# A change to a kernel

A Trainium2 kernel in raw Bass. Each change is traced through the code before it is run; then its result is given, and at the end why.

## The inputs

From the reference program:

~~~python
kernel_name = 'mk_seq_postln_d2_jaxref_r2_342a64'
~~~

The reference program's inputs, by name, type and shape:

~~~text
L0_attn_x: float32 [8, 1024, 512]
L0_attn_Wq: float32 [512, 128]
L0_attn_bq: float32 [128]
L0_attn_Wk: float32 [512, 128]
L0_attn_bk: float32 [128]
L0_attn_Wv: float32 [512, 128]
L0_attn_bv: float32 [128]
L0_attn_Wa: float32 [512, 1]
L0_attn_ba: float32 [1]
L0_attn_Wb: float32 [512, 1]
L0_attn_bb: float32 [1]
L0_attn_Wg: float32 [512, 128]
L0_attn_bg: float32 [128]
L0_attn_Wo: float32 [128, 512]
L0_attn_bo: float32 [512]
L0_ffn_qweights: int32 [6, 512, 512]
L0_ffn_scales: float32 [6, 512, 32]
L0_ffn_biases: float32 [6, 512]
L0_ffn_lora_a: float32 [6, 32, 512]
L0_ffn_lora_b: float32 [6, 512, 32]
L0_ffn_ln_gamma: float32 [3, 512]
L0_ffn_ln_beta: float32 [3, 512]
L1_attn_Wq: float32 [512, 512]
L1_attn_Wkv: float32 [512, 128]
L1_attn_Wk: float32 [128, 512]
L1_attn_Wv: float32 [128, 0]
L1_attn_Wo: float32 [512, 512]
L1_attn_q_g: float32 [32]
L1_attn_k_g: float32 [32]
L1_ffn_U1: float32 [512, 128]
L1_ffn_V1: float32 [128, 2048]
L1_ffn_b1: float32 [2048]
L1_ffn_U2: float32 [2048, 128]
L1_ffn_V2: float32 [128, 512]
L1_ffn_b2: float32 [512]
~~~

## The kernel

This version passes the check below. Parts that the changes do not touch are left out, as marked.

~~~python
import math
from contextlib import ExitStack
import concourse.bass as bass
from concourse import mybir
F32 = mybir.dt.float32
F32R = mybir.dt.float32r
I32 = mybir.dt.int32
U8 = mybir.dt.uint8
ALU = mybir.AluOpType
ACT = mybir.ActivationFunctionType
P = 128
LN_EPS = 1e-5
LO_ROW = 32
def wait(eng, sem, value):
    if isinstance(value, int) and value <= 0:
        return
    eng.wait_ge(sem, value)
# ... lines 18 to 39 left out
class KeptInSbuf:
    def __init__(self, nc, w, shape):
        batches, _, dim = shape
# ... lines 43 to 65 left out
def delta_rule_and_weights(nc, x, w, consts, masks, x1, q, kept):
# ... lines 67 to 69 left out
    GB = 4
    GROUPS = batches // GB
    CHUNKS = steps // P
    LEVELS = P.bit_length() - 1
# ... lines 74 to 86 left out
    with nc.cleanup_on_exit(), ExitStack() as ctx:
# ... lines 88 to 101 left out
        both, kvab_tile = [P, 2, GB, P], [P, GB, KV]
        gate, khat, kvab, DT, A, qkA, qkT, XZ, S, x_in, x_res = ([None] * GROUPS for _ in range(11))
        gate[0], khat[0], kvab[0], DT[0], qkA[0] = lay(W_at[0], [
# ... lines 105 to 107 left out
        qkT[0], XZ[0], S[0], A[0], diag = lay(W_at[1], [
            ("qkT0", both, F32), ("XZ0", four_slots, F32), ("S0", [P, GB, 2, P], F32), ("A0", wide_tile, F32), ("diag", wide_tile, F32)], W_at[2])
        *L, MnT, M_both, Z_both, mask_both, zeros = lay(W_at[2], [(f"L{i}", [P, PAIRS, P], F32) for i in range(1, LEVELS)] + [
            ("MnT", wide_tile, F32), ("M_both", [P, PAIRS, P], F32), ("Z_both", [P, PAIRS, P], F32), ("mask_both", [P, LEVELS, P], F32), ("zeros", [P, P], F32)], W_at[3])
# ... lines 112 to 114 left out
        w_lo, xT_hi, xT_lo, A[1], DT[1], UT = lay(W_at[4], [
            ("w_lo", [P, KT, COLS], F32R), ("xT_hi", [P, GB, KT, P], F32R), ("xT_lo", [P, GB, KT, P], F32R), ("A1", wide_tile, F32), ("DT1", wide_tile, F32),
            ("UT", wide_tile, F32)], W_at[6])
        mask, wo_st, sq = lay(kept.b_all_at, [("mask", [P, LEVELS, P], I32), ("wo_st", [P, dim], F32), ("sq", [P, P], F32)], kept.x_in_at)
        gate[1], khat[1], kvab[1], PT, S[1] = lay(kept.x_in_at, [
            ("gate1", wide_tile, F32), ("khat1", wide_tile, F32), ("kvab1", kvab_tile, F32), ("PT", wide_tile, F32), ("S1", [P, GB, 2, P], F32)], kept.free_at)
        (w_st, x_in[0], x_in[1], w_hi, qkT[1], XZ[1], bR, wU, qkA[1], og, ogT_hi, ogT_lo, z, x_res[0], x_res[1], wo_hi, wo_lo,
         scale, ss, ss_floor, rn, ab, stats, mv, veps, rstd, minus_half, eps, b_qg, minus_mean, shift, nought) = lay(kept.free_at, [
            ("w_st", [P, KT, COLS], F32), ("x_in0", [P, GB, dim], F32), ("x_in1", [P, GB, dim], F32), ("w_hi", [P, KT, COLS], F32R),
            ("qkT1", both, F32), ("XZ1", four_slots, F32), ("bR", wide_tile, F32), ("wU", wide_tile, F32), ("qkA1", both, F32),
# ... lines 125 to 127 left out
            ("ss", column, F32), ("ss_floor", column, F32), ("rn", column, F32), ("ab", [P, GB, 2], F32),
            ("stats", [P, GB, 6], F32), ("mv", [P, GB, 2], F32), ("veps", column, F32), ("rstd", column, F32),
# ... lines 130 to 132 left out
        ident = ident4[:, 0, :]
        level_L, = lay(at_of["wo_st"], [("level_L", [P, PAIRS, P], F32)], at_of["sq"])
# ... lines 135 to 153 left out
        pair = [p[:, :].rearrange("p (s z n) -> p s z n", s=2, z=2) for p in p_pair]
        pair4 = [p[:, :].rearrange("p (s n) -> p s n", s=GB) for p in p_pair]
# ... lines 156 to 165 left out
        def inverse_T(g, s):
            return state(g, s // 2)[:, X_B if s % 2 else Z_A, :]
# ... lines 168 to 175 left out
        Y_ps_of = [p_wide[:, 0:P], p_tr[1][:, 0:P]]
        X_ps_of = [p[:, 0:P] for p in p_pair]
        last_ps_of = [p[:, 0:P].rearrange("p (y n) -> p y n", y=2) for p in p_pair]
        kT_halves = [p[:, 0:2 * P].rearrange("p (s n) -> p s n", s=2) for p in p_tr]
        decay_halves = [p[:, 0:2 * P].rearrange("p (s n) -> p s n", s=2) for p in (p_wide, p_pj[1])]
        p_q, p_g = p_pj
# ... lines 182 to 188 stand in the diff
        prep_names = """scale_in unit_done small_in b_all_in lb_in la_early_in la_late_in x_first lb_hi_done lb_lo_done la_hi_done la_lo_done lbT_ps lbT_done
            dequant_done rows_used wT_ps W_hi_done W_lo_done""".split()
        w_ = {n: sem(f"weights_{n}") for n in prep_names}
        q_in = [sem(f"weights_q_in{l}") for l in range(QLAYERS)]
        x_in_dma = [sem(f"x_in_dma{g}") for g in range(GROUPS)]
        x_res_dma = [sem(f"x_res_dma{g}") for g in range(GROUPS)]
# ... lines 195 to 199 left out
        def state_used(c):
            return not isinstance(c, int) or c < CHUNKS - 1
        def rows(dram, c, g):
            return dram[g * GB:(g + 1) * GB, bass.ds(c * P, P), :].rearrange("b p d -> p b d")
        def order(text):
            pieces = []
            for word in text.split():
                what, *i = word.rstrip("'").split(".")
                i = tuple(int(v) for v in i)
# ... lines 209 to 216 stand in the diff
            Y.2.0 T.2.0 Y.2.1 T.2.1 attn.0.2' X.2.0 X.2.1 z.0' attn.1.0'
            Y.3.0 T.3.0 Y.3.1 T.3.1 attn.1.1' X.3.0 X.3.1 stats.0' attn.1.2'
            Y.4.0 T.4.0 Y.4.1 T.4.1 attn.2.0' X.4.0 X.4.1 z.1' attn.2.1'
            Y.5.0 T.5.0 Y.5.1 T.5.1 attn.2.2' X.5.0 X.5.1 z.2' stats.1' attn.3.0'
            Y.6.0 T.6.0 Y.6.1 T.6.1 attn.3.1' attn.3.2' inverse.0 inverse.1 z.3'""")
        def dequants(*tiles):
# ... lines 223 to 228 left out
        ORDER_PREVIOUS = with_more({
            ("norm", 1, 2): [("unit", 0, 0)] + dequants((0, 0)),
            ("norm", 3, 2): dequants((0, 1)),
            ("kh", 0, 0): dequants((0, 2), (0, 3))})
        ORDER_LAST = with_more({
            ("norm", 1, 2): dequants((1, 0)),
            ("norm", 3, 2): dequants((1, 1)),
            ("kh", 0, 0): dequants((1, 2), (1, 3)),
            ("X", (1, 1), 0): dequants((2, 0)),
            ("X", (2, 0), 0): [("la_hi", 0, 0)],
            ("X", (2, 1), 0): dequants((2, 1)),
            ("X", (3, 0), 0): [("la_hi", 1, 0)],
            ("stats", 0, 1): [("la_lo", 0, 0), ("lb_hi", 0, 0), ("lb_hi", 1, 0)],
            ("X", (4, 0), 0): dequants((2, 2)) + [("lb_hi", 2, 0), ("lb_lo", 0, 0)],
            ("z", 1, 1): [("norm", 0, 1), ("la_lo", 1, 0), ("la_hi", 2, 0)],
            ("X", (5, 0), 0): dequants((2, 3)) + [("la_hi", 3, 0)],
            ("stats", 1, 1): dequants((3, 0)) + [("la_lo", 2, 0)],
            ("inverse", 0, 0): [("la_lo", 3, 0), ("norm", 1, 1), ("KS", 0, 0)]})
        def tail(text):
            units = ((CHUNKS - 1, 1), (CHUNKS - 1, 0))
            order = []
            for word in text.split():
                what, *i = word.rstrip("'").split(".")
                i = tuple(int(v) for v in i)
# ... lines 253 to 259 stand in the diff
            tile.4.0 dequant.5.0 low.4.0 tile.4.1 dequant.5.1 low.4.1 tile.4.2 dequant.5.2 low.4.2 tile.4.3 dequant.5.3 low.4.3
            tile.5.0 low.5.0 tile.5.1 low.5.1 tile.5.2 low.5.2 tile.5.3 low.5.3 whole_banks""")
        RING = [piece[:2] for piece in TAIL if piece[0] in ("lbT", "tile")]
        EARLY_PIECES = len([piece for piece in TAIL[:TAIL.index(("ogT", 0, (CHUNKS - 1, 1)))] if piece[0] in ("lbT", "tile")])
        EARLY_BANKS = (p_tr[0], p_tr[1], p_pj[0], p_pj[1])
        LATE_BANKS = (p_tr[0], p_tr[1], p_wide, p_pair[0])
        RING_BANK = [EARLY_BANKS[n % 4] if n < EARLY_PIECES else LATE_BANKS[(n - EARLY_PIECES) % 4] for n in range(len(RING))]
        def ring_bank(*piece):
            return RING_BANK[RING.index(piece)]
        def ring_read(eng, bank, pieces):
            for n in reversed(range(pieces)):
                if RING_BANK[n] is bank:
                    what, i = RING[n]
                    if what == "lbT":
# ... lines 274 to 278 left out
        def ring_free(eng, *piece):
            n = RING.index(piece)
            bank = RING_BANK[n]
            if not ring_read(eng, bank, n):
                if bank is p_wide:
                    eng.wait_ge(s_["PT_done"], GROUPS * CHUNKS)
                elif bank is p_pair[0]:
                    eng.wait_ge(s_["inverse_done"], 2 * GROUPS * CHUNKS)
# ... lines 287 to 290 left out
        def run(eng, pieces):
            def preparation(*rounds, order=ORDER):
                for what, i, behind in order:
                    if what in pieces and behind < len(rounds):
                        pieces[what](*rounds[behind], i)
            preparation((0, 0))
            preparation((0, 1), (0, 0))
            with eng.Fori(1, CHUNKS - 1) as c:
                preparation((c, 0), (c - 1, 1), (c - 1, 0))
                preparation((c, 1), (c, 0), (c - 1, 1))
            preparation((CHUNKS - 1, 0), (CHUNKS - 2, 1), (CHUNKS - 2, 0), order=ORDER_PREVIOUS)
            preparation((CHUNKS - 1, 1), (CHUNKS - 1, 0), (CHUNKS - 2, 1), order=ORDER_LAST)
            for what, i, unit in TAIL:
                if what in pieces:
                    pieces[what](*unit, i)
        @block.sync
        def _(sp):
# ... lines 308 to 319 left out
            def store(c, g):
                for s in range(GB):
                    wait(sp, s_["x1_done"], GB * (GROUPS * c + g) + s + 1)
                    sp.dma_start(rows(x1, c, g)[:, s, :], z[:, s, :]).then_inc(x1_out[s], 16)
            def load(c, g):
                wait(sp, s_["xT_ps"], GB * (GROUPS * c + g - 1))
# ... lines 326 to 357 left out
            sp.wait_ge(s_["inverse_ps"], 2 * GROUPS * CHUNKS)
            for i, l in enumerate(kept.BIAS_LAYERS):
                sp.dma_start(kept.b_all[:, i, :], q["biases"][l:l + 1, :].to_broadcast([P, dim])).then_inc(w_["b_all_in"], 16)
            sp.wait_ge(s_["PT_ps"], GROUPS * CHUNKS)
# ... lines 362 to 379 left out
        def _(pool):
# ... lines 381 to 389 left out
            def root(c, g, h):
# ... lines 391 to 394 left out
            def identity(c, g, h):
                n = GROUPS * c + g
                if h == 0:
                    if not isinstance(n, int) or n > 1:
                        wait_apart(pool, s_["Y_ps"], 2 * (LEVELS - 1) * (n - 1), (s_["filled"], FILLED))
                    for h in range(PAIRS):
                        nc.gpsimd.tensor_copy(state(g, h)[:, X_A:X_B + 1, :], ident4[:, 0:2, :]).then_inc(s_["x_ident"], 1)
            def diag_(c, g, h):
# ... lines 403 to 405 left out
                nc.gpsimd.tensor_tensor(diag[:, half, :], ident4[:, half, :], ab[:, half, 1:2].to_broadcast([P, 2, P]), ALU.mult).then_inc(s_["diag_done"], 1)
            def part(c, g, i):
                if i == 2:
                    pool.wait_ge(s_["M_both_done"], 2 * (GROUPS * c + g) + 2)
                nc.gpsimd.tensor_tensor(M_part[i][:, :, :], M_both[:, :, :], mask_both[:, i, :].unsqueeze(1).to_broadcast([P, PAIRS, P]),
                                        ALU.mult).then_inc(s_["M_part_done"], 1)
            def kA(c, g, _):
# ... lines 413 to 415 left out
                nc.gpsimd.tensor_tensor(qkA[g][:, 1, :, :], qkT[g][:, 1, :, :], A[g][:, :, :], ALU.mult).then_inc(s_["kA_done"], 1)
            def qA(c, g, _):
# ... lines 418 to 420 left out
                nc.gpsimd.tensor_tensor(qkA[g][:, 0, :, :], qkT[g][:, 0, :, :], A[g][:, :, :], ALU.mult).then_inc(s_["qA_done"], 1)
            def ogT(c, g, _):
# ... lines 423 to 434 left out
            def residual(s):
                def piece(c, g, _):
# ... lines 437 to 441 left out
            def lb_lo(c, g, _):
# ... lines 443 to 452 left out
            run(pool, {"KS": residual(0), "U": residual(1), "PT": residual(2), "S": residual(3), "xT": identity, "root": root, "diag": diag_, "part": part, "kA": kA, "qA": qA, "ogT": ogT, "stats": stats_,
                       "lb_lo": lb_lo, "la_lo": la_lo})
        @block.scalar
        def _(act):
# ... lines 457 to 471 left out
            nc.scalar.activation(w_hi[:, :, :], w_st[:, :, :], ACT.Copy).then_inc(s_["w_hi_done"], 1)
            nc.scalar.activation(wo_hi[:, :], wo_st[:, :], ACT.Copy).then_inc(s_["w_hi_done"], 1)
            act.wait_ge(s_["b_in"], B_IN)
            act.wait_ge(s_["bank_written"], 2)
            def seed(c, g, s):
                n = GROUPS * c + g
                if s < 2:
                    wait(act, z_done[2 + s], n - 1)
                else:
                    act.wait_ge(s_["kv_done"], GB * n + s - 1)
                nc.scalar.activation(p_pj[s % 2][:, 0:KV], b_kvab[:, :], ACT.Copy).then_inc(s_["seeded"], 1)
            def xT(c, g, s):
                act.wait_ge(s_["xT_ps"], GB * (GROUPS * c + g) + s + 1)
                nc.scalar.activation(xT_hi[:, s, :, :], tr4[s % 2], ACT.Copy).then_inc(s_["xT_hi_done"], 1)
                seed(c, g, s)
            def square(c, g, s):
                n = GROUPS * c + g
                act.wait_ge(s_["kv_ps"], GB * n + s + 1)
                wait(act, s_["sq_done"], GB * n + s)
                nc.scalar.activation(sq[:, :], p_pj[s % 2][:, K_OF], ACT.Square,
                                     accum_out=ss[:, s:s + 1]).then_inc(s_["sq_done"], 1)
            def copy_(c, g, s):
                nc.scalar.activation(kvab[g][:, s, :], p_pj[s % 2][:, 0:KV], ACT.Copy).then_inc(s_["kv_done"], 1)
            def ab_(c, g, h):
# ... lines 496 to 498 left out
                nc.scalar.activation(ab[:, half, :], kvab[g][:, half, AB_OF], ACT.Sigmoid).then_inc(s_["ab_done"], 1)
            def q_out(c, g, _):
                act.wait_ge(s_["q_ps"], GROUPS * c + g + 1)
                nc.scalar.activation(qkT[g][:, 0, :, :], p_q[:, :].rearrange("p (s n) -> p s n", s=GB), ACT.Identity, bias=b_qg[:, 0:1]).then_inc(s_["q_done"], 1)
            def g_out(c, g, _):
                act.wait_ge(s_["g_ps"], GROUPS * c + g + 1)
                nc.scalar.activation(gate[g][:, :, :], p_g[:, :].rearrange("p (s n) -> p s n", s=GB), ACT.Sigmoid, bias=b_qg[:, 1:2]).then_inc(s_["g_done"], 1)
# ... lines 506 to 511 stand in the diff
            def ogT(c, g, _):
                act.wait_ge(s_["og_done"], GROUPS * c + g + 1)
                nc.scalar.activation(ogT_hi[:, :, :], og[:, :, :], ACT.Copy).then_inc(s_["ogT_hi_done"], 1)
            def T(c, g, at):
                i, h = at
                act.wait_ge(s_["Z_ps"], 2 * ((LEVELS - 1) * (GROUPS * c + g) + i - 1) + h + 1)
                if i < LEVELS - 1:
                    nc.scalar.activation(in_two(Z_both[:, h, :], i), T_ps_of(h, i), ACT.Copy).then_inc(s_["Z_done"], 1)
                else:
                    nc.scalar.activation(state(g, h)[:, Z_B:Z_A + 1, :], kk_halves[h], ACT.Copy).then_inc(s_["Z_done"], 1)
            def Y(c, g, at):
                i, h = at
                if i > 1:
                    act.wait_ge(s_["Y_ps"], 2 * ((LEVELS - 1) * (GROUPS * c + g) + i - 1) + h + 1)
                    nc.scalar.activation(L[i][:, h, :], Y_ps_of[h], ACT.Copy).then_inc(s_["L_done"], 1)
            def norm(c, g, s):
# ... lines 528 to 530 left out
            def lb_hi(c, g, i):
                act.wait_ge(w_["lb_in"], 16)
                part = slice(2 * KT * i, 2 * KT * (i + 1))
                nc.scalar.activation(lb3[:, part, 0:2, :], lb[:, part, :].unsqueeze(2).to_broadcast([P, 2 * KT, 2, RANK]), ACT.Copy).then_inc(w_["lb_hi_done"], 1)
            def la_hi(c, g, l):
                act.wait_ge(w_["la_early_in" if l < EARLY else "la_late_in"], 48)
                nc.scalar.activation(of_layer(la_early, la_late, l), of_layer(la_st_early, la_st_late, l), ACT.Copy).then_inc(w_["la_hi_done"], 1)
            def lbT_(c, g, l):
                act.wait_ge(w_["lbT_ps"], l + 1)
                nc.scalar.activation(of_layer(lbT_early, lbT_late, l), ring_bank("lbT", l)[0:STACK, :], ACT.Copy).then_inc(w_["lbT_done"], 1)
            def tile(c, g, i):
# ... lines 542 to 548 stand in the diff
            dve.wait_ge(s_["w_hi_done"], 2)
            nc.vector.tensor_tensor(w_lo[:, :, :], w_st[:, :, :], as_f32(w_hi[:, :, :]), ALU.subtract).then_inc(s_["w_lo_done"], 1)
            nc.vector.tensor_tensor(wo_lo[:, :], wo_st[:, :], as_f32(wo_hi[:, :]), ALU.subtract).then_inc(s_["w_lo_done"], 1)
            settled = (s_["filled"], FILLED)
            dve.wait_ge(*settled)
            def xT(c, g, s):
                dve.wait_ge(s_["xT_hi_done"], GB * (GROUPS * c + g) + s + 1)
                nc.vector.tensor_tensor(xT_lo[:, s, :, :], tr4[s % 2], as_f32(xT_hi[:, s, :, :]),
                                        ALU.subtract).then_inc(s_["xT_lo_done"], 1)
            def root(c, g, h):
                n = GROUPS * c + g
                half = slice(2 * h, 2 * h + 2)
                if isinstance(c, int) and (c, g, h) == (0, 0, 0):
                    dve.wait_ge(s_["mask_in"], 16)
                    nc.vector.tensor_copy(mask_f32[:, :, :], mask[:, :, :]).then_inc(s_["mask_f32_done"], 1)
                dve.wait_ge(s_["sq_done"], GB * n + 2 * h + 2)
                nc.vector.tensor_scalar(ss_floor[:, half], ss[:, half], 1e-24, None, ALU.max).then_inc(s_["floor_done"], 1)
            def decay(c, g, h):
# ... lines 567 to 569 left out
                for s in (2 * h, 2 * h + 1):
                    nc.vector.tensor_tensor_scan(DT[g][:, s, :], decay_halves[h][:, s % 2, :], diag[:, s, :], 0.0, ALU.mult, ALU.add).then_inc(s_["DT_done"], 1)
            def A_(c, g, h):
                for s in (2 * h, 2 * h + 1):
                    nc.vector.tensor_tensor_scan(A[g][:, s, :], decay_halves[h][:, s % 2, :], zeros[:, :], 1.0, ALU.mult, ALU.add).then_inc(s_["A_done"], 1)
            def kh(c, g, h):
# ... lines 576 to 579 left out
                nc.vector.tensor_tensor(khat[g][:, half, :], kvab[g][:, half, K_OF], rn[:, half].unsqueeze(2).to_broadcast([P, 2, P]), ALU.mult).then_inc(s_["khat_done"], 1)
            def MnT_(c, g, h):
# ... lines 582 to 584 left out
                if isinstance(c, int) and (c, g, h) == (0, 0, 0):
                    dve.wait_ge(s_["mask_f32_done"], 1)
                    dve.wait_ge(s_["mask_ps"], 1)
                    nc.vector.tensor_tensor(mask_both[:, 0:4, :], mask_f32[:, 0:4, :], pair4[0], ALU.add)
                    nc.vector.tensor_tensor(mask_both[:, 4:, :], mask_f32[:, 4:, :], pair4[1][:, 0:LEVELS - 4, :], ALU.add).then_inc(s_["mask_done"], 1)
                if h == 0:
                    dve.wait_ge(s_["x_ident"], PAIRS * n + PAIRS)
                dve.wait_ge(s_["DT_done"], GB * n + 2 * h + 2)
                nc.vector.scalar_tensor_tensor(MnT[:, two, :], kk_halves[h], -1.0, DT[g][:, two, :], ALU.mult, ALU.mult).then_inc(s_["MnT_done"], 1)
            mask_bits = mask_both[:, :, :].bitcast(I32)
            def X0(c, g, h):
                n = GROUPS * c + g
                if isinstance(c, int) and (c, g, h) == (0, 0, 0):
                    dve.wait_ge(s_["mask_done"], 1)
                    dve.wait_ge(s_["w_ident"], 1)
                wait_apart(dve, s_["MnT_done"], 2 * n + h + 1, settled)
                nc.vector.copy_predicated(every_second(state(g, h)[:, X_B, :], 1), every_second(mask_bits[:, 0, :], 1), every_second(MnT[:, 2 * h + 1, :], 1))
# ... lines 602 to 604 left out
                nc.vector.tensor_tensor(M_both[:, h, :], X_ps_of[h], MnT[:, 2 * h, :], ALU.add).then_inc(s_["M_both_done"], 1)
            def Y(c, g, at):
# ... lines 607 to 609 left out
                wait_apart(dve, s_["Y_ps"], 2 * ((LEVELS - 1) * (GROUPS * c + g) + i - 1) + h + 1, settled)
                nc.vector.copy_predicated(L[i][:, h, :], mask_bits[:, i, :], Y_ps_of[h]).then_inc(s_["L_done"], 1)
            def X(c, g, at):
                i, h = at
                dve.wait_ge(s_["X_ps"], 2 * ((LEVELS - 2) * (GROUPS * c + g) + i - 1) + h + 1)
                nc.vector.tensor_tensor(X_of(g, h, i), in_two(X_ps_of[h], i), X_of(g, h, i), ALU.add).then_inc(s_["X_done"], 1)
            def inverse(c, g, h):
                n = GROUPS * c + g
                dve.wait_ge(s_["inverse_ps"], 2 * n + h + 1)
                dve.wait_ge(s_["Z_done"], 2 * (LEVELS - 1) * n + 2 * (LEVELS - 2) + h + 1)
                both = state(g, h)[:, X_B::2, P // 2:]
                nc.vector.tensor_tensor(both, last_ps_of[h], both, ALU.add).then_inc(s_["inverse_done"], 1)
            def KS(c, g, _):
# ... lines 623 to 629 stand in the diff
                nc.vector.tensor_tensor(wU[:, :, :], pair4[0], DT[g][:, :, P - 1:P].to_broadcast([P, GB, P]), ALU.mult).then_inc(s_["wU_done"], 1)
            def PT_(c, g, _):
                dve.wait_ge(s_["PT_ps"], GROUPS * c + g + 1)
                nc.vector.tensor_tensor(PT[:, :, :], wide, DT[g][:, :, :], ALU.mult).then_inc(s_["PT_done"], 1)
            def O(c, g, _):
                n = GROUPS * c + g
                dve.wait_ge(s_["O_ps"], n + 1)
                nc.vector.tensor_tensor(og[:, :, :], small, gate[g][:, :, :], ALU.mult).then_inc(s_["og_done"], 1)
            def new_S(c, g, h):
                if not state_used(c):
                    return
# ... lines 641 to 647 stand in the diff
                if s == 0:
                    dve.wait_ge(s_["res_done"], GB * n + GB)
                wait(dve, x1_out[s], 16 * n)
                dve.wait_ge(attn_ps[s], n + 1)
                nc.vector.tensor_tensor(z[:, s, :], p_pj[s % 2][:, :], x_res[g][:, s, :], ALU.add).then_inc(z_done[s], 1)
            def stats_(c, g, s):
                n = GROUPS * c + g
                dve.wait_ge(z_done[s], n + 1)
                nc.vector.bn_stats(stats[:, s, :], z[:, s, :]).then_inc(s_["stats_done"], 1)
                wait_apart(dve, s_["stats_done"], GB * n + s + 1, settled)
                nc.vector.bn_aggr(mv[:, s, :], stats[:, s, :]).then_inc(s_["mv_done"], 1)
            def unit_(c, g, _):
# ... lines 660 to 662 left out
            def dequant(c, g, i):
                l, k = i
                dve.wait_ge(q_in[l], 16)
                tile = rows_of[l % 4][:, k, :].rearrange("p (g n) -> p g n", g=QGROUPS)
                nc.vector.scalar_tensor_tensor(tile, tile.bitcast(I32), QUANT_STEP, scale[:, l, k, :].unsqueeze(2).to_broadcast([P, QGROUPS, dim // QGROUPS]),
                                               ALU.subtract, ALU.mult).then_inc(w_["dequant_done"], 1)
            def low(c, g, i):
# ... lines 670 to 676 stand in the diff
            pe.wait_ge(s_["consts_in"], 16)
            pe.wait_ge(s_["filled"], FILLED)
            mm = nc.tensor.matmul
            for i in range(2):
                mm(p_pj[i][:, :], ident, ident4[:, :, :].rearrange("p s n -> p (s n)"), start=True, stop=True).then_inc(s_["bank_written"], 1)
            def xT(c, g, s):
                n = GROUPS * c + g
# ... lines 684 to 687 left out
                for k in range(KT):
                    last = nc.tensor.transpose(tr4[s % 2][:, k, :], x_in[g][:, s, k * P:(k + 1) * P], ident)
                last.then_inc(s_["xT_ps"], 1)
            def kv(c, g, s):
# ... lines 692 to 697 left out
                for k in range(KT):
                    mm(out, xT_hi[:, s, k, :], w_hi[:, k, cols], start=False, stop=False, skip_group_check=True)
                    mm(out, xT_hi[:, s, k, :], w_lo[:, k, cols], start=False, stop=False, skip_group_check=True)
                pe.wait_ge(s_["xT_lo_done"], GB * n + s + 1)
                for k in range(KT):
                    last = mm(out, xT_lo[:, s, k, :], w_hi[:, k, cols], start=False, stop=k == KT - 1, skip_group_check=True)
                last.then_inc(s_["kv_ps"], 1)
            def columns_product(out, cols, k, part):
                weights, moving = ((w_hi, xT_hi), (w_lo, xT_hi), (w_hi, xT_lo))[part]
                return mm(out[:, :], weights[:, k, cols], moving[:, :, k, :], start=k == part == 0, stop=k == KT - 1 and part == 2)
# ... lines 708 to 723 left out
            def decay(c, g, h):
                n = GROUPS * c + g
                if h == 0:
                    wait(pe, s_["PT_done"], n)
# ... lines 728 to 730 left out
                for s in (2 * h, 2 * h + 1):
                    last = nc.tensor.transpose(decay_halves[h][:, s % 2, :], ab[:, s, 0:1].to_broadcast([P, P]), ident)
                last.then_inc(s_["decay_ps"], 1)
            def kT(c, g, h):
                n = GROUPS * c + g
                if isinstance(c, int) and (c, g, h) == (0, 0, 0):
                    pe.wait_ge(s_["mask_f32_done"], 1)
                    for i in range(LEVELS):
                        last = nc.tensor.transpose(pair4[i // 4][:, i % 4, :], mask_f32[:, i, :], ident)
                    last.then_inc(s_["mask_ps"], 1)
                pe.wait_ge(s_["khat_done"], 2 * n + h + 1)
                for s in (2 * h, 2 * h + 1):
                    last = nc.tensor.transpose(kT_halves[h][:, s % 2, :], khat[g][:, s, :], ident)
                last.then_inc(s_["kT_ps"], 1)
            def kk(c, g, h):
                n = GROUPS * c + g
                pe.wait_ge(s_["kT_done"], 2 * n + h + 1)
                if h == 0:
                    wait(pe, s_["og_done"], n)
                for s in (2 * h, 2 * h + 1):
                    last = mm(kk_halves[h][:, s % 2, :], qkT[g][:, 1, s, :], qkT[g][:, 1, s, :], start=True, stop=True)
                last.then_inc(s_["kk_ps"], 1)
            def M(c, g, h):
                n = GROUPS * c + g
                pe.wait_ge(s_["MnT_done"], 2 * n + h + 1)
                if h == 0:
                    pe.wait_ge(s_["A_done"], GB * n + 2)
                    wait(pe, s_["S_done"], min(GB * n, STATES) if isinstance(n, int) else GB * n)
                    if isinstance(n, int) and n > 0:
                        pe.wait_ge(s_["UT_done"], n)
                    if isinstance(n, int) and n == 0:
                        pe.wait_ge(s_["mask_done"], 1)
                nc.tensor.transpose(Y_ps_of[h], MnT[:, 2 * h, :], ident)
                nc.tensor.transpose(X_ps_of[h], MnT[:, 2 * h + 1, :], ident).then_inc(s_["M_ps"], 1)
            def x_made(n, i, h):
                if i == 1:
                    pe.wait_ge(s_["W0_done"], 2 * n + h + 1)
                else:
                    pe.wait_ge(s_["X_done"], 2 * ((LEVELS - 2) * n + i - 2) + h + 1)
            def T(c, g, at):
                i, h = at
                x_made(GROUPS * c + g, i, h)
                nc.tensor.transpose(kk_halves[h][:, 0, :], state(g, h)[:, X_B, :], ident)
                nc.tensor.transpose(kk_halves[h][:, 1, :], state(g, h)[:, X_A, :], ident).then_inc(s_["Z_ps"], 1)
            def Y(c, g, at):
# ... lines 776 to 778 left out
                if i == 1:
                    pe.wait_ge(s_["M_both_done"], 2 * n + h + 1)
                else:
                    pe.wait_ge(s_["M_part_done"], (LEVELS - 2) * n + i - 1)
                stationary = M_both if i == 1 else M_part[i]
                mm(in_two(Y_ps_of[h], i), stationary[:, h, :], X_of(g, h, i), start=True, stop=True).then_inc(s_["Y_ps"], 1)
            def X(c, g, at):
                i, h = at
                e = 2 * ((LEVELS - 1) * (GROUPS * c + g) + i - 1) + h + 1
                pe.wait_ge(s_["Z_done"], e)
                pe.wait_ge(s_["L_done"], e)
                mm(X_ps_of[h], Z_both[:, h, :], L[i][:, h, :], start=True, stop=True).then_inc(s_["X_ps"], 1)
            def inverse(c, g, h):
                i = LEVELS - 1
                e = 2 * ((LEVELS - 1) * (GROUPS * c + g) + i - 1) + h + 1
                pe.wait_ge(s_["Z_done"], e)
                pe.wait_ge(s_["L_done"], e)
                mm(last_ps_of[h][:, 0, :], state(g, h)[:, Z_B, :], L[i][:, h, P // 2:], start=True, stop=True)
                mm(last_ps_of[h][:, 1, :], L[i][:, h, :], state(g, h)[:, Z_A, P // 2:], start=True, stop=True).then_inc(s_["inverse_ps"], 1)
# ... lines 798 to 804 stand in the diff
            def U(c, g, _):
                n = GROUPS * c + g
                pe.wait_ge(s_["inverse_done"], 2 * n + 2)
                pe.wait_ge(s_["bR_done"], n + 1)
# ... lines 809 to 819 stand in the diff
                    last = mm(wide[:, s, :], UT[:, s, :], qkT[g][:, 0, s, :], start=True, stop=True)
                last.then_inc(s_["PT_ps"], 1)
            def O(c, g, _):
                n = GROUPS * c + g
                pe.wait_ge(s_["qA_done"], n + 1)
                for s in range(GB):
                    mm(small[:, s, :], S[g][:, s, 0, :], qkA[g][:, 0, s, :], start=s == 0, stop=False, skip_group_check=True)
                pe.wait_ge(s_["PT_done"], n + 1)
                for s in range(GB):
                    last = mm(small[:, s, :], khat[g][:, s, :], PT[:, s, :], start=False, stop=s == GB - 1, skip_group_check=True)
                last.then_inc(s_["O_ps"], 1)
            def S_(c, g, _):
                if not state_used(c):
# ... lines 833 to 841 stand in the diff
                s, part = at if isinstance(at, tuple) else (at, None)
                n = GROUPS * c + g
                if not part:
                    pe.wait_ge(s_["ogT_lo_done"], n + 1)
                    if s >= 2:
                        pe.wait_ge(z_done[s - 2], n + 1)
                    elif not isinstance(n, int) or n < GROUPS * CHUNKS - 1:
# ... lines 849 to 852 left out
                for i, (weights, moving) in enumerate(((ogT_hi, wo_hi), (ogT_hi, wo_lo), (ogT_lo, wo_hi))):
                    if part is None or i == part:
                        last = mm(out, weights[:, s, :], moving[:, :], start=i == 0, stop=i == 2)
                        if i == 2:
                            last.then_inc(attn_ps[s], 1)
            def lbT_(c, g, l):
                if l == 0:
                    pe.wait_ge(w_["lb_lo_done"], 1)
                ring_free(pe, "lbT", l)
                for k in range(KT):
                    last = nc.tensor.transpose(ring_bank("lbT", l)[0:STACK, k * P:(k + 1) * P], as_f32(lb3[:, KT * l + k, :, :]).rearrange("p c r -> p (c r)"), ident)
                last.then_inc(w_["lbT_ps"], 1)
            def tile(c, g, i):
# ... lines 866 to 870 left out
                for k in range(KT):
                    last = mm(out[:, k * P:(k + 1) * P], rows_of[l % 4][:, k, j * P:(j + 1) * P], ident, start=k == 0, stop=False, is_transpose=True, skip_group_check=True)
# ... lines 873 to 875 left out
                    pe.wait_ge(w_["la_lo_done"], l + 1)
                    pe.wait_ge(w_["lbT_done"], l + 1)
                mm(out[:, :], of_layer(la_early, la_late, l)[:, j * P:(j + 1) * P], of_layer(lbT_early, lbT_late, l), start=False, stop=True,
                   skip_group_check=True).then_inc(w_["wT_ps"], 1)
            def whole_banks(c, g, _):
                pe.wait_ge(s_["UT_done"], GROUPS * c + g + 1)
                pe.wait_ge(s_["ogT_lo_done"], GROUPS * c + g + 1)
# ... lines 883 to 889 stand in the diff
    LAYERS = kept.LAYERS
    BLOCKS = LAYERS // 2
    R = kept.R
    RT = R // P
    STREAMS = 2
    STEPS = chunk_steps // P
    assert dim == 512 and RT == KT == 4 and STREAMS * RT == batches and BLOCKS == 3
    with nc.cleanup_on_exit(), ExitStack() as ctx:
# ... lines 898 to 907 left out
        ident = kept.ident4[:, 0, :]
# ... lines 909 to 920 left out
        stats = per_stream("stats", [P, RT, 6])
# ... lines 922 to 927 left out
        S = [{n: sem(f"{n}_{m}") for n in names} for m in range(STREAMS)]
# ... lines 929 to 974 left out
        def run(eng, stages, order, closing):
            for what, m, b, i, behind in order:
                if not behind and what in stages:
                    stages[what](0, m, b, i)
            with eng.Fori(1, STEPS) as t:
                for what, m, b, i, behind in order:
                    if what in stages:
                        stages[what](t - behind, m, b, i)
            for word in closing.split():
                what, _, i = word.partition(".")
                i = int(i or 0)
                if what == "leave":
                    stages[what](STEPS - 1, 1, LAST, i)
                else:
                    stages[what](i)
# ... lines 990 to 992 left out
        def lin_free(eng, t, *piece):
# ... lines 994 to 999 left out
            wait(eng, S[m][signal], count)
        last_leaves = [lin_of["leave", 1, LAST, r] for r in range(RT)]
        dead = {"W0": (S[1]["lin_ps"], RT * (BLOCKS * (STEPS - 1) + 1)), "W1": (S[1]["mlp_ps"], KT * ((BLOCKS - 1) * (STEPS - 1) + 1)),
# ... lines 1003 to 1022 left out
        def _(sp):
# ... lines 1024 to 1050 left out
        def _(pool):
# ... lines 1052 to 1065 left out
            run(pool, {"up": up, "leave": leave}, ORDER, "leave.0 leave.1 leave.2 leave.3")
            mlp["gpsimd"](pool)
        @block.scalar
        def _(act):
            def enter(t, m, b, k):
                s = S[m]
                act.wait_ge(s["xT_ps"], KT * t + k + 1)
                nc.scalar.activation(h_hi[m][:, k, :], tr[k][:, :], ACT.Copy).then_inc(s["h_hi_done"], 1)
# ... lines 1074 to 1079 left out
            def down(t, m, b, k):
# ... lines 1081 to 1085 left out
                nc.scalar.activation(h_hi[m][:, k, :], h(m, k), ACT.Copy).then_inc(s["h_hi_done"], 1)
            def seed(t, m, b, r):
                lin_free(act, t, "up", m, b, r)
                nc.scalar.activation(lin_of["up", m, b, r][:, :], b_all[:, BIAS_LAYERS.index(2 * b), :], ACT.Copy).then_inc(S[m]["seeded"], 1)
# ... lines 1090 to 1095 left out
            run(act, {"enter": enter, "turn": turn, "down": down, "seed": seed, "up": up, **first}, ORDER_ACT,
                "U1 V1 U2 xT.0 xT.1 V2 xT.2 xT.3 P")
            steps_of_mlp()
        @block.vector
        def _(dve):
# ... lines 1101 to 1107 left out
            def row_stats(t, m, b, r, src):
                s = S[m]
                n = RT * ((BLOCKS + 1) * t + b) + r
                nc.vector.bn_stats(stats[m][:, r, :], src).then_inc(s["stats_done"], 1)
                wait_apart(dve, s["stats_done"], n + 1, (filled, 1))
                nc.vector.bn_aggr(mv[m][:, r, :], stats[m][:, r, :]).then_inc(s["mv_done"], 1)
            def up(t, m, b, r):
# ... lines 1115 to 1117 left out
                if b == 0 and r == 0:
                    wait(dve, s["x_out"], 16 * t)
# ... lines 1120 to 1158 left out
            run(dve, {"enter": enter, "up": up, "turn": turn, "down": down, "leave": leave, **first}, ORDER_DVE,
                "leave.0 xT.0 xT.1 U1 leave.1 xT.2 xT.3 leave.2 V1.0 U2.0 P leave.3")
            steps_of_mlp()
        @block.tensor
        def _(pe):
            mm = nc.tensor.matmul
            def enter(t, m, b, k):
                s = S[m]
                if k == 0:
                    wait(pe, x_in_dma[m], 16 * t)
                if m == 0:
                    wait(pe, S[1]["g_lo_done"], KT * (BLOCKS * t - 1) + k + 1)
                else:
                    pe.wait_ge(S[0]["h_lo_done"], KT * BLOCKS * t + k + 1)
                for r in range(RT):
                    last = nc.tensor.transpose(tr[k][:, r * P:(r + 1) * P], x_in[m][:, r, k * P:(k + 1) * P], ident)
                last.then_inc(s["xT_ps"], 1)
            def up(t, m, b, r):
# ... lines 1177 to 1179 left out
                for k in range(KT):
# ... lines 1181 to 1183 left out
                    mm(out, x_hi, W_hi[2 * b][:, k, :], start=False, stop=False, skip_group_check=True)
                    mm(out, x_hi, W_lo[2 * b][:, k, :], start=False, stop=False, skip_group_check=True)
                    last = mm(out, x_lo, W_hi[2 * b][:, k, :], start=False, stop=k == KT - 1, skip_group_check=True)
                last.then_inc(s["lin_ps"], 1)
            def turn(t, m, b, k):
# ... lines 1189 to 1197 left out
                for r in range(RT):
                    last = nc.tensor.transpose(tr[k][:, r * P:(r + 1) * P], y[m][:, r, k * P:(k + 1) * P], ident)
                last.then_inc(s["yT_ps"], 1)
            def down_part(t, m, b, j, chunks):
# ... lines 1202 to 1204 left out
                for k in chunks:
                    if j == 0:
                        pe.wait_ge(s["g_lo_done"], KT * (BLOCKS * t + b) + k + 1)
                    mm(out, W_hi[2 * b + 1][:, k, cols], g_hi[m][:, k, :], start=k == 0, stop=False)
                    mm(out, W_lo[2 * b + 1][:, k, cols], g_hi[m][:, k, :], start=False, stop=False)
                    last = mm(out, W_hi[2 * b + 1][:, k, cols], g_lo[m][:, k, :], start=False, stop=k == KT - 1)
# ... lines 1211 to 1216 left out
            def leave_part(t, m, b, r, chunks):
# ... lines 1218 to 1220 left out
                for k in chunks:
                    if r == 0:
                        pe.wait_ge(s["g_lo_done"], KT * (BLOCKS * t + b) + k + 1)
                    mm(out, g_hi[m][:, k, span], W_hi[2 * b + 1][:, k, :], start=False, stop=False, skip_group_check=True)
                    mm(out, g_hi[m][:, k, span], W_lo[2 * b + 1][:, k, :], start=False, stop=False, skip_group_check=True)
                    last = mm(out, g_lo[m][:, k, span], W_hi[2 * b + 1][:, k, :], start=False, stop=k == KT - 1, skip_group_check=True)
                return last
            def leave_residual(t, m, b, r):
# ... lines 1229 to 1232 left out
                for k in range(KT):
                    mm(out[:, k * P:(k + 1) * P], h(m, k)[:, r * P:(r + 1) * P], ident, start=k == 0, stop=False, is_transpose=True, skip_group_check=True)
# ... lines 1235 to 1247 left out
            run(pe, {"enter": enter, "up": up, "turn": turn, "down": down, "head": head, "leave": leave, **first}, ORDER_PE,
                "leave.0 xT.0 xT.1 leave.1 xT.2 xT.3 leave.2 P leave.3")
            steps_of_mlp()
def low_rank_mlp(nc, sem_of, x3, w, out, kept, rows, tr, last_leaves, dead, at_of):
# ... lines 1252 to 1256 left out
    RT = R // P
# ... lines 1258 to 1294 left out
    eps, minus_half, stats, mv, veps, rstd = lay(at_of["free"], [
        ("eps", [P, RT], F32), ("minus_half", [P, RT], F32), ("stats", [P, RT, 6], F32), ("mv", [P, RT, 2], F32), ("veps", [P, RT], F32),
        ("rstd", [P, RT], F32)], nc.sbuf_usable_end)
    ident = kept.ident4[:, 0, :]
# ... lines 1299 to 1303 left out
    s_ = {n: sem(n) for n in names}
# ... lines 1305 to 1320 left out
    def load_weights(sp):
        sp.wait_ge(*dead["W0"])
# ... lines 1323 to 1390 left out
    def scalar(act):
        def weight(n):
            act.wait_ge(w_in[n], 16)
            nc.scalar.activation(w_hi[n][:], w_st[n][:], ACT.Copy).then_inc(s_["w_hi_done"], 1)
        def enter(u, k):
            act.wait_ge(s_["xT_ps"], KT * u + k + 1)
            nc.scalar.activation(xT_hi[:, k, :], p_io[k % 2][:, :], ACT.Copy).then_inc(s_["xT_hi_done"], 1)
        def enter_p(u, i):
            act.wait_ge(s_["p_ps"], u + 1)
            nc.scalar.activation(p_hi[i][:, :], p_p[:, :], ACT.Copy).then_inc(s_["p_hi_done"], 1)
        def leave_q(u, i):
            act.wait_ge(s_["g_used"], FT * u + FT)
            nc.scalar.activation(q_hi[:, :], p_q[i][:, :], ACT.Copy).then_inc(s_["q_hi_done"], 1)
# ... lines 1404 to 1423 left out
        return {**{n: lambda _, n=n: weight(n) for n in HI_ORDER}, "xT": lambda k: enter(0, k), "P": lambda _: enter_p(0, 0)}, all_steps
    def vector(dve):
# ... lines 1426 to 1442 left out
        def leave(t, i, r):
            u = 2 * t + i
            n = RT * u + r + 1
            if r == 0:
                dve.wait_ge(s_["res_done"], RT * u + RT)
                wait(dve, x_out[i], 16 * t)
# ... lines 1449 to 1451 left out
            if r == 0:
                wait(dve, s_["x_done"], RT * u)
            nc.vector.bn_stats(stats[:, r, :], z[i][:, r, :]).then_inc(s_["stats_done"], 1)
            wait_apart(dve, s_["stats_done"], n, FILLED)
            nc.vector.bn_aggr(mv[:, r, :], stats[:, r, :]).then_inc(s_["mv_done"], 1)
# ... lines 1457 to 1487 left out
        return {"xT": lambda k: enter(0, k), "P": lambda _: enter_p(0, 0), **{n: lambda i, n=n: low_part(n, i) for n in ("U1", "V1", "U2")}}, all_steps
    def tensor(pe):
        mm = nc.tensor.matmul
        def thrice(out, lhs, rhs, first, last):
            mm(out, lhs[0], rhs[0], start=first, stop=False)
            mm(out, lhs[0], rhs[1], start=False, stop=False)
            return mm(out, lhs[1], rhs[0], start=False, stop=last)
        def enter(t, i, k):
# ... lines 1496 to 1503 left out
            else:
                wait(pe, s_["z_done"], RT * (u - 1) - 1 + k)
            for r in range(RT):
                last = nc.tensor.transpose(p_io[k % 2][:, r * P:(r + 1) * P], x_in[i][:, r, k * P:(k + 1) * P], ident)
# ... lines 1508 to 1513 left out
        def q_part(u, i, e):
            pe.wait_ge(s_["g_lo_done"], FT * u + e + 1)
            if e == 0:
                wait(pe, s_["q_lo_done"], u - 1)
# ... lines 1518 to 1553 left out
        def first_p(_):
# ... lines 1555 to 1564 left out
        return {"xT": lambda k: enter(0, 0, k), "P": first_p}, all_steps
# ... lines 1566 to 1597 left out
~~~

## The check

Each version is built for the chip and then run in the instruction-level simulator with its race detector on. The run must end, and the outputs must be finite and agree with the reference within bounds. A version can fail by a data race, a semaphore race, a deadlock, NaN or inf, wrong values, a read of memory that it has not written, or a refusal by the build. The simulator fills memory that was never written with NaN and refuses most reads of bytes that still belong to an earlier tile.

## Change 1, to the kernel above

~~~diff
--- before.py
+++ after.py
@@ -182,7 +182,7 @@
         names = """consts_in mask_in w_ident w_in b_in bo_in res_done w_hi_done w_lo_done bank_written seeded filled
             xT_ps xT_hi_done xT_lo_done kv_ps sq_done floor_done kv_done ab_done rn_done khat_done
             kT_ps kT_done q_ps q_done g_ps g_done decay_ps diag_done DT_done A_done kA_done qA_done kk_ps MnT_done M_ps W0_done
-            x_ident mask_f32_done mask_ps mask_done M_both_done M_part_done Y_ps L_done Z_ps Z_done X_ps X_done inverse_ps inverse_done KS_ps bR_done U_ps UT_ps wU_done UT_done PT_ps PT_done
+            x_ident mask_f32_done mask_ps mask_done M_both_done M_part_done Y_ps L_done Z_ps Z_done X_ps X_done inverse_ps inverse_done KS_ps bR_done U_ps UT_ps wU_done ST_ps ST_done UT_done PT_ps PT_done
             S_ps S_done O_ps og_done ogT_hi_done ogT_lo_done stats_done mv_done
             mean_done veps_done rstd_done shift_done x1_done""".split()
         s_ = {n: sem(n) for n in names}
@@ -209,8 +209,8 @@
                 pieces.append((what, i if len(i) > 1 else i[0], word.count("'")))
             return pieces
         ORDER = order("""
-            xT.0 xT.1 KS.0' kv.0 sq.0 copy.0 stats.2'' U.0' xT.2 kv.1 sq.1 copy.1 ab.0 root.0 diag.0 stats.3'' PT.0' xT.3 norm.0'' norm.1''
-            S.0' kv.2 sq.2 copy.2 decay.0 kh.0 A.0 O.0' kT.0 kv.3 sq.3 copy.3 new_S.0' root.1 ab.1 diag.1 new_S.1' ogT.0'
+            xT.0 xT.1 KS.0' kv.0 sq.0 copy.0 stats.2'' U.0' xT.2 kv.1 sq.1 copy.1 ab.0 wU.0' ST.0'' root.0 diag.0 PT.0' stats.3'' xT.3 norm.0'' norm.1''
+            kv.2 sq.2 copy.2 S.0' decay.0 kh.0 A.0 O.0' kT.0 kv.3 sq.3 copy.3 new_S.0' root.1 ab.1 diag.1 new_S.1' ogT.0'
             q.0 q.1 q.2 kk.0 MnT.0 kh.1 decay.1 q.3 q.4 q.5 q.6 q.7 q.8 kT.1 A.1 M.0 W0.0 q.9 q.10 q.11 kk.1 qout.0 MnT.1 g.0 g.1 g.2 M.1 g.3 g.4 g.5 W0.1
             part.2 part.3 part.4 part.5 part.6 kA.0 g.6 g.7 g.8 g.9 g.10 g.11 qA.0 norm.2'' norm.3''
             Y.1.0 T.1.0 Y.1.1 T.1.1 gout.0 attn.0.0' X.1.0 X.1.1  attn.0.1'
@@ -253,7 +253,7 @@
                 order.append((what, i if len(i) > 1 else i[0] if i else 0, units[word.count("'")]))
             return order
         TAIL = tail("""
-            stats.2' lbT.0 stats.3' lbT.1 U tile.0.0 norm.2' norm.3' lbT.2 PT low.0.0 tile.0.1 S new_S.0 new_S.1 low.0.1 tile.0.2 O low.0.2 tile.0.3 lbT.3 low.0.3
+            stats.2' lbT.0 stats.3' lbT.1 U wU tile.0.0 norm.2' norm.3' lbT.2 PT low.0.0 tile.0.1 S new_S.0 new_S.1 low.0.1 tile.0.2 O low.0.2 tile.0.3 lbT.3 low.0.3
             ogT dequant.3.1 tile.1.0 low.1.0 attn.0 tile.1.1 attn.1 z.0 stats.0 low.1.1 tile.1.2 z.1 attn.2 low.1.2 stats.1 norm.0 tile.1.3 attn.3 z.2 low.1.3
             tile.2.0 stats.2 norm.1 z.3 low.2.0 tile.2.1 stats.3 norm.2 low.2.1 tile.2.2 la_hi.4 la_lo.4 dequant.3.2 norm.3 low.2.2 tile.2.3 la_hi.5 la_lo.5
             dequant.3.3 lbT.4 low.2.3 tile.3.0 dequant.4.0 lbT.5 low.3.0 tile.3.1 dequant.4.1 low.3.1 tile.3.2 dequant.4.2 low.3.2 tile.3.3 dequant.4.3 low.3.3
@@ -506,6 +506,11 @@
             def U(c, g, _):
                 act.wait_ge(s_["UT_ps"], GROUPS * c + g + 1)
                 nc.scalar.activation(UT[:, :, :], pair4[1], ACT.Copy).then_inc(s_["UT_done"], 1)
+            def ST(c, g, _):
+                if not state_used(c):
+                    return
+                act.wait_ge(s_["ST_ps"], GROUPS * c + g + 1)
+                nc.scalar.activation(S[g][:, :, 1, :], pair4[1], ACT.Copy).then_inc(s_["ST_done"], 1)
             def kT(c, g, h):
                 act.wait_ge(s_["kT_ps"], 2 * (GROUPS * c + g) + h + 1)
                 nc.scalar.activation(qkT[g][:, 1, 2 * h:2 * h + 2, :], kT_halves[h], ACT.Copy).then_inc(s_["kT_done"], 1)
@@ -542,7 +547,7 @@
                 l, j = i
                 act.wait_ge(w_["wT_ps"], KT * l + j + 1)
                 nc.scalar.activation(kept.W_hi[l][:, j, :], ring_bank("tile", i)[:, :], ACT.Copy).then_inc(w_["W_hi_done"], 1)
-            run(act, {"xT": xT, "ab": ab_, "sq": square, "copy": copy_, "qout": q_out, "gout": g_out, "U": U, "kT": kT, "ogT": ogT, "T": T, "Y": Y, "norm": norm,
+            run(act, {"xT": xT, "ab": ab_, "sq": square, "copy": copy_, "qout": q_out, "gout": g_out, "U": U, "ST": ST, "kT": kT, "ogT": ogT, "T": T, "Y": Y, "norm": norm,
                       "lb_hi": lb_hi, "la_hi": la_hi, "lbT": lbT_, "tile": tile})
         @block.vector
         def _(dve):
@@ -623,7 +628,7 @@
                 n = GROUPS * c + g
                 dve.wait_ge(s_["KS_ps"], n + 1)
                 nc.vector.tensor_tensor(bR[:, :, :], kvab[g][:, :, V_OF], wide, ALU.subtract).then_inc(s_["bR_done"], 1)
-            def U(c, g, _):
+            def wU_(c, g, _):
                 if not state_used(c):
                     return
                 dve.wait_ge(s_["U_ps"], GROUPS * c + g + 1)
@@ -641,7 +646,7 @@
                 n = GROUPS * c + g
                 dve.wait_ge(s_["S_ps"], 2 * n + h + 1)
                 for s in (2 * h, 2 * h + 1):
-                    nc.vector.scalar_tensor_tensor(S[g][:, s, :, :], S[g][:, s, :, :], A[g][:, s, P - 1:P], pair[s // 2][:, s % 2, :, :],
+                    nc.vector.scalar_tensor_tensor(S[g][:, s, 0, :], S[g][:, s, 0, :], A[g][:, s, P - 1:P], pair[s // 2][:, s % 2, 0, :],
                                                    ALU.mult, ALU.add).then_inc(s_["S_done"], 1)
             def z_(c, g, s):
                 n = GROUPS * c + g
@@ -670,7 +675,7 @@
                 l, j = i
                 dve.wait_ge(w_["W_hi_done"], KT * l + j + 1)
                 nc.vector.tensor_tensor(kept.W_lo[l][:, j, :], ring_bank("tile", i)[:, :], as_f32(kept.W_hi[l][:, j, :]), ALU.subtract).then_inc(w_["W_lo_done"], 1)
-            run(dve, {"xT": xT, "root": root, "decay": decay, "kh": kh, "A": A_, "MnT": MnT_, "W0": X0, "Y": Y, "X": X, "inverse": inverse, "KS": KS, "U": U, "PT": PT_, "O": O, "new_S": new_S,
+            run(dve, {"xT": xT, "root": root, "decay": decay, "kh": kh, "A": A_, "MnT": MnT_, "W0": X0, "Y": Y, "X": X, "inverse": inverse, "KS": KS, "wU": wU_, "PT": PT_, "O": O, "new_S": new_S,
                       "z": z_, "stats": stats_, "unit": unit_, "dequant": dequant, "low": low})
         @block.tensor
         def _(pe):
@@ -798,7 +803,7 @@
             def KS(c, g, _):
                 n = GROUPS * c + g
                 pe.wait_ge(s_["kA_done"], n + 1)
-                wait(pe, s_["S_done"], GB * (n - 1))
+                wait(pe, s_["ST_done"], n - 1)
                 for s in range(GB):
                     last = mm(wide[:, s, :], qkA[g][:, 1, s, :], S[g][:, s, 1, :], start=True, stop=True)
                 last.then_inc(s_["KS_ps"], 1)
@@ -809,11 +814,20 @@
                 for s in range(GB):
                     last = mm(pair4[1][:, s, :], bR[:, s, :], inverse_T(g, s), start=True, stop=True)
                 last.then_inc(s_["UT_ps"], 1)
+            def wU_(c, g, _):
                 if not state_used(c):
                     return
+                pe.wait_ge(s_["UT_done"], GROUPS * c + g + 1)
                 for s in range(GB):
-                    last = mm(pair4[0][:, s, :], inverse_T(g, s), bR[:, s, :], start=True, stop=True)
+                    last = nc.tensor.transpose(pair4[0][:, s, :], UT[:, s, :], ident)
                 last.then_inc(s_["U_ps"], 1)
+            def ST(c, g, _):
+                if not state_used(c):
+                    return
+                pe.wait_ge(s_["S_done"], GB * (GROUPS * c + g + 1))
+                for s in range(GB):
+                    last = nc.tensor.transpose(pair4[1][:, s, :], S[g][:, s, 0, :], ident)
+                last.then_inc(s_["ST_ps"], 1)
             def PT_(c, g, _):
                 pe.wait_ge(s_["UT_done"], GROUPS * c + g + 1)
                 for s in range(GB):
@@ -833,9 +847,9 @@
                     return
                 n = GROUPS * c + g
                 pe.wait_ge(s_["wU_done"], n + 1)
+                wait(pe, s_["ST_done"], n)
                 for s in range(GB):
-                    mm(pair[s // 2][:, s % 2, 0, :], wU[:, s, :], khat[g][:, s, :], start=True, stop=True)
-                    last = mm(pair[s // 2][:, s % 2, 1, :], khat[g][:, s, :], wU[:, s, :], start=True, stop=True)
+                    last = mm(pair[s // 2][:, s % 2, 0, :], wU[:, s, :], khat[g][:, s, :], start=True, stop=True)
                     if s % 2:
                         last.then_inc(s_["S_ps"], 1)
             def attn(c, g, at):
@@ -883,7 +897,7 @@
                 for out in (p_small, p_pair[1]):
                     mm(out[:, :], la_late[:, 0, 0:P], lbT_late[:, 0, :], start=True, stop=True)
             run(pe, {"xT": xT, "kv": kv, "q": q_, "g": g_, "decay": decay, "kT": kT, "kk": kk, "M": M, "Y": Y, "T": T, "X": X, "inverse": inverse,
-                     "KS": KS, "U": U, "PT": PT_, "S": S_, "O": O, "attn": attn, "lbT": lbT_, "tile": tile, "whole_banks": whole_banks})
+                     "KS": KS, "U": U, "wU": wU_, "ST": ST, "PT": PT_, "S": S_, "O": O, "attn": attn, "lbT": lbT_, "tile": tile, "whole_banks": whole_banks})
 def quantised_and_low_rank_steps(nc, x1, w, x3, w_last, out, kept):
     batches, chunk_steps, dim = x1.shape
     KT = dim // P
~~~

### Trace

1. Hunks in diff order.
- Names: adds semaphores `ST_ps` and `ST_done`.
- ORDER: `wU.0'` and `ST.0''` go in after `ab.0`; `PT.0'` moves ahead of `stats.3''`; `S.0'` moves after `copy.2`.
- TAIL: adds `wU` after `U`.
- ScalarE: new `ST` copies `pair4[1]` (bank `p_pair[1]`) to `S[g][:, :, 1, :]`, increments `ST_done`; registered in `run`.
- VectorE: `U` renamed `wU_`; `new_S` updates only plane 0 of S; registration follows.
- TensorE `KS`: waits `ST_done` at `n - 1` in place of `S_done`.
- TensorE `U`: loses its second product; new `wU_` transposes UT into `pair4[0]` after `UT_done`; new `ST` transposes S plane 0 into `pair4[1]`.
- TensorE `S_`: adds `wait(pe, s_["ST_done"], n)`, drops the z=1 products; registration follows.

2. Algebra. The old second product was `inverse_T.T @ bR`, and `pair4[1]` holds `bR.T @ inverse_T`, which is its transpose. Transposing UT therefore gives the same matrix. Plane 1 was updated by `khat.T @ wU`, the transpose of plane 0's `wU.T @ khat`, with the same scalar decay `A[g][:, s, P-1:P]`. For a transpose to keep the decay, that column must be equal over partitions; the old code applied it alike to both planes, and decay comes from a broadcast `ab[:, s, 0:1]` transposed, which is the same on every partition. Values hold.

3. Operand legality. UT and S are F32, the ident is F32, and the outputs are PSUM blocks of 128 fp32 columns, four to a 2 KiB bank. ScalarE reads PSUM and writes SBUF. All legal. SBUF gains no tensor.

4. Counts, first trips. With n = GROUPS*c + g and two groups, `preparation((0, 0))` and `preparation((0, 1), (0, 0))` have no third round, so no `ST`. S(n=0) waits for 0 and is skipped. KS(0) and KS(1) wait for -1 and 0, skipped. Both use the initial plane 1, whose fill is left out. At c = 1 the first round has ST of n=0, then S of n=1, which needs `ST_done` 1: met. The next round has KS(2), needing 1: met. A middle trip: KS(n) runs one round after ST(n-2), whose count is n-1. The numbers agree.

5. Does a cycle exist inside a round? TensorE goes U, xT.2, kv.1, wU, ST, PT, xT.3, kv.2, S. ScalarE goes U, xT.2, sq.1, copy.1, ab.0, ST. TensorE `wU_` waits only for ScalarE's U, which needs `UT_ps`, already incremented. TensorE `S_` waits for `wU_done` and `ST_done`, both from work behind earlier pieces. VectorE `wU_` precedes `root.0`. ScalarE's `ST` waits for a TensorE piece that precedes everything ScalarE then supplies. No cycle in the printed pieces.

6. Bank `p_pair[1]` in a loop trip. U of n writes `pair4[1]`; ScalarE reads it into UT. ST of n-1 then writes the same bank. Which line orders ST's write after the read? ST's own wait is `pe.wait_ge(s_["S_done"], GB * (GROUPS * c + g + 1))`, which concerns VectorE's `new_S` of n-1, a round earlier. It says nothing of UT. The cover comes from the neighbour ahead on TensorE, `wU_` of n: `pe.wait_ge(s_["UT_done"], GROUPS * c + g + 1)`. In the loop `state_used` is true for a symbolic c, so the wait is emitted and the bank is free.

7. The last preparations. `preparation((CHUNKS - 1, 0), (CHUNKS - 2, 1), (CHUNKS - 2, 0))`: wU is of chunk CHUNKS-2, used, so its wait stands. Next, `preparation((CHUNKS - 1, 1), (CHUNKS - 1, 0), (CHUNKS - 2, 1))`: U.0' and wU.0' are of (CHUNKS-1, 0), ST.0'' is of (CHUNKS-2, 1). In TensorE `wU_`, `if not state_used(c): return` stands before the `UT_done` wait, and CHUNKS-1 is not below CHUNKS-1, so the piece emits nothing. ST's chunk CHUNKS-2 is used, so it is emitted. TensorE now writes `pair4[1]` with UT products of n = 2*CHUNKS-2, then runs xT.2 and kv.1, then overwrites `pair4[1]` with transposes.

8. Can another wait between those two supply the order? ST's `S_done` target was met by `new_S` in the preceding round. For kv.1 the printed wait is `xT_lo_done` at GB*n + 2, made by VectorE from ScalarE's xT.1, which lies before U.0' in ScalarE's queue. Its seed is also made in xT.1's `seed(c, g, s)`. TensorE xT.2 needs `tr4[0]` drained, the work of xT.0. Nothing that these pieces consume lies after U.0' on ScalarE. Parts of xT and kv (684 to 687, 692 to 697) are left out and may wait for more, but their data needs do not include UT. `PT_`, which does wait for `UT_done`, is now after ST in ORDER.

9. Does TensorE order help? It orders writes with writes. ScalarE's `nc.scalar.activation(UT[:, :, :], pair4[1], ACT.Copy)` is another queue, free to be still reading. The Trainium skill's PSUM page says that engines on one bank and quadrant at once raise a collision and that the hardware does not arbitrate. So ScalarE's read of UT and ST's writes are unordered. Earlier code showed the same need for the last chunk: M's `pe.wait_ge(s_["UT_done"], n)` guards this bank where the chunk skips its state work, but M comes after ST.

10. Remaining places. M writes `p_pair[1]` in the last round with S skipped, so no direct `ST_done` wait; `MnT_done` comes through `kk` and `kT_done`, and ScalarE's `kT` is after ST in its queue, so that closes. `new_S` of plane 0 against O's read: VectorE's O waits `O_ps` and precedes `new_S`. ST's write of plane 1 against KS's read: KS leads through bR, UT, wU, S and `S_done` to ST, closed. Tail `wU` returns on both engines; no ST is needed there. `wU_` writing `pair4[0]`: U waited `inverse_done` for that bank's earlier reader.

11. Weighing. Loop trips, counts and values hold. The only fault found is the last round's ST overwriting `p_pair[1]` with no order after ScalarE's read of UT, since `wU_` returns before its wait. It is a missing order on every schedule, though values might survive by timing. The forecast is a data race on PSUM; the residual doubt is the left-out lines of TensorE's xT and kv.

Verdict before the run: it fails with a data race (chance of passing: 12 in 100).

### Result

The version failed with a data race.

~~~text
PsumBankConflict: PSUM bank conflict (core 0): Activation READ(delta_p_pair1) and the earlier PE WRITE(delta_p_pair1) both use PSUM bank 7, partitions 0-31, and nothing orders them: the earlier instruction is PE instruction #2979 and engine Activation is only synchronized with PE instructions through #2959.
Prior Instruction I-4572 :  PE Matmult out=[dt.float32@delta_p_pair1_set+384:[[512, 128], [1, 128]]] in=[dt.float32@kept_ident4_61_set:[[512, 128], [1, 128]], dt.float32@delta_S1_106_set+768:[[1024, 128], [1, 128]]] start_tensor_calc=True stop_tensor_calc=True is_transpose=True tile_size=(128, 128) tile_position=(0, 0)  update:S[delta_ST_ps]++1
Current Instruction I-1528 : ACT Activation wait:S[delta_UT_ps]>=15 out=[dt.float32@delta_UT_98_set:[[512, 128], [1, 512]]] in=[dt.float32@delta_p_pair1_set:[[512, 128], [1, 512]], 0, 1, 0] func=ActivationFunctionType.Copy  update:S[delta_UT_done]++1
~~~

## Trying a fix

Steps 7 to 9 found it: `UT_ps>=15` is U of n=14, and the PE write at `delta_p_pair1+384` from `delta_S1` is the fourth transpose of ST for n=13. The wait in TensorE `wU_` must precede its return; there it orders both last units.

~~~diff
--- before.py
+++ after.py
@@ -816,7 +816,7 @@
                 last.then_inc(s_["UT_ps"], 1)
             def wU_(c, g, _):
+                pe.wait_ge(s_["UT_done"], GROUPS * c + g + 1)
                 if not state_used(c):
                     return
-                pe.wait_ge(s_["UT_done"], GROUPS * c + g + 1)
                 for s in range(GB):
                     last = nc.tensor.transpose(pair4[0][:, s, :], UT[:, s, :], ident)
~~~

For n=14 TensorE now waits for `UT_done` 15 before ST of n=13 writes the bank, so ScalarE's read is over. No increment or tile changes. The extra waits, there and in the tail, follow U on TensorE, and ScalarE's U needs only `UT_ps` and pieces ahead of it, so no cycle appears. The remaining risk is a second conflict or a memory reuse in the left-out lines that the first error hid. Chance of passing: 88 in 100.

The patched version passed the check.

The run confirms that the moved wait closes the fault, with no second one in the simulator (not run on a chip). "must precede its return" is too strong: ST could wait itself for the next unit's `UT_done`. The patch cures but over-orders: for n=15 no ST follows, `PT_` and `whole_banks` have their own waits, and `tile.0.0` is put behind ScalarE's copy of UT, although it writes another bank and does not read UT. The rest of the change stays.

## Why change 1 failed

The rule comes from the Trainium skill's PSUM page: accesses by two engines to one bank and quadrant must be ordered by a semaphore. Before the change there was no ST, and the next writer of `pair4[1]` after the last chunk's first U was M of the following unit, behind its own `UT_done` wait.

A chip could be harmed: the page says that a collision is not arbitrated and can give wrong data, and ST could also overwrite UT's values before they are read.

The trace in hindsight. The forecast before the first run was right, and by the real cause. Steps 6 and 7 decided it and hold.

Step 4 is wrong in one detail: KS(1) runs in the first trip of the `Fori` loop, where the count is not a Python int, so `wait` does not skip it but emits a wait for 0, which is met at once.

Step 8 rested partly on left-out lines of TensorE's xT and kv. The message settles that doubt: no wait in them orders the pair. The patched version moves one wait and changes nothing else, and its pass supports the counts of step 4 and the search for a cycle in step 5.

To carry over. When a piece that writes a PSUM bank relies on an earlier piece's wait, check every iteration, the last ones included, for a condition that drops that wait while the writer is still emitted, for example because it handles an older unit.
